# A change to a kernel

A Trainium2 kernel in raw Bass. Each change is traced through the code before it is run; then its result is given, and at the end why.

## The inputs

The reference program's inputs, by name, type and shape:

~~~text
x: float32 [4, 1024, 256]
ctx_1024: float32 [4, 64, 256]
g_xattn: float32 [1]
g_ffn: float32 [1]
L0_xattn_Wq: float32 [256, 256]
L0_xattn_Wk: float32 [256, 256]
L0_xattn_Wv: float32 [256, 256]
L0_xattn_gru_wih: float32 [768, 256]
L0_xattn_gru_whh: float32 [768, 256]
L0_xattn_gru_bih: float32 [768]
L0_xattn_gru_bhh: float32 [768]
L0_xattn_slot_norm_w: float32 [256]
L0_xattn_input_norm_w: float32 [256]
L0_ffn_gate_w: float32 [16, 256]
L0_ffn_up_w: float32 [16, 1024, 256]
L0_ffn_up_b: float32 [16, 1024]
L0_ffn_gw: float32 [16, 1024, 256]
L0_ffn_gb: float32 [16, 1024]
L0_ffn_down_w: float32 [16, 256, 1024]
L0_ffn_down_b: float32 [16, 256]
L0_ffn_sh_gate_w: float32 [512, 256]
L0_ffn_sh_up_w: float32 [512, 256]
L0_ffn_sh_down_w: float32 [256, 512]
~~~

## The kernel

This version passes the check below. Parts that the changes do not touch are left out, as marked.

~~~python
import concourse.bass as bass
from concourse import mybir
from contextlib import ExitStack
F32 = mybir.dt.float32
F32R = mybir.dt.float32r
F16 = mybir.dt.float16
I32 = mybir.dt.int32
U32 = mybir.dt.uint32
ALU = mybir.AluOpType
ACT = mybir.ActivationFunctionType
AX = mybir.AxisListType.X
P = 128
GROUP = 512
BLK = GROUP // P
RSQRT_MAGIC = 0x5F3759DF
class Steps:
    def __init__(self, eng, sem, done=0):
        self.eng, self.sem, self.n = eng, sem, done
    def add(self, ins):
        ins.then_inc(self.sem, 1)
        self.n += 1
    def wait(self):
        self.eng.wait_ge(self.sem, self.n)
    def do(self, ins):
        self.add(ins)
        self.wait()
# ... lines 27 to 33 left out
def flamingo_kernel(nc, x, ctx_tok, tanh_in, wq, wk_t, wv_t, wih_t, whh_t, vectors, gate_t,
                    w_expert, gate_b, up_b, down_b, w_shared, out):
    T, D = x.shape
    M = ctx_tok.shape[0]
    B = 4
    MB = M // B
    KC = D // P
    G = T // GROUP
    PAIRS = B // 2
    GPP = G // PAIRS
# ... lines 44 to 47 left out
    with ExitStack() as whole:
# ... lines 49 to 54 left out
        def sem(name):
            return whole.enter_context(nc.semaphore(name))
# ... lines 57 to 61 left out
        slots = ssb("slots", [P, KC, T])
# ... lines 63 to 123 left out
        with ExitStack() as setup:
# ... lines 125 to 149 left out
            W = 3 * D // 2
# ... lines 151 to 183 left out
            def _(act):
# ... lines 185 to 201 left out
                for k in range(KC):
                    last = nc.scalar.activation(kq_f[:, k, :], bank[:, 0, k * M:(k + 1) * M], ACT.Copy,
                                                scale=scaled_w[:, k:k + 1])
# ... lines 205 to 226 left out
            def _(pool):
# ... lines 228 to 233 left out
                nc.gpsimd.affine_select(out=ident[:, :], in_=ident[:, :], compare_op=ALU.not_equal, fill=1.0,
                                        base=0, pattern=[[-1, P]], channel_multiplier=1).then_inc(c_pool, 1)
# ... lines 236 to 243 left out
                for j in range(GPP):
                    nc.gpsimd.affine_select(out=own_block[:, :, :], in_=own_block[:, :, :], compare_op=ALU.not_equal,
                                            fill=1.0, base=-BLK * j, pattern=[[-1, BLK], [0, P]],
                                            channel_multiplier=1).then_inc(c_pool, 1)
                    n += 1
                    pool.wait_ge(c_pool, n)
                for h in range(2):
                    part = pick_group[:, h, :].rearrange("p (b m) -> p b m", b=2)
                    for sign, base in ((1, -BLK * h), (-1, BLK * h + BLK - 1)):
                        nc.gpsimd.affine_select(out=part, in_=part, compare_op=ALU.is_ge, fill=0.0, base=base,
                                                pattern=[[-sign * 2 * BLK, 2], [0, MB]],
                                                channel_multiplier=sign).then_inc(c_pool, 1)
# ... lines 256 to 258 left out
                nc.gpsimd.tensor_tensor(whh_lo[:, :, :], whh_sb[:, :, :], whh_hi[:, :, :].bitcast(F32),
                                        ALU.subtract).then_inc(p_wlo, 1)
                for b in range(B):
                    lo = (b % 2) * MB
                    pool.wait_ge(a_whi, 2 + b)
                    nc.gpsimd.tensor_tensor(kq_lo[:, :, b, lo:lo + MB], kq_f[:, :, b * MB:(b + 1) * MB],
                                            kq_hi[:, :, b, lo:lo + MB].bitcast(F32), ALU.subtract).then_inc(p_wlo, 1)
# ... lines 266 to 308 left out
            def _(dve):
# ... lines 310 to 318 left out
                nc.vector.tensor_scalar(scaled_w[:, :], vecs[:, 12:14], SCALE, None, ALU.mult).then_inc(v_vec, 1)
# ... lines 320 to 331 left out
                def normalise(g):
                    for t in range(g * BLK, (g + 1) * BLK):
                        nc.vector.tensor_scalar(xs[:, t, :], xs[:, t, :], mv[:, t, 0:1], rstd[:, t:t + 1],
                                                ALU.subtract, ALU.mult).then_inc(n_x, 1)
# ... lines 336 to 342 left out
                for g in range(G1):
                    dve.wait_ge(t_x, g + 1)
                    sl = slice(g * GROUP, (g + 1) * GROUP)
                    nc.vector.tensor_copy(slots[:, :, sl], turn[:, g % 2, :, :]).then_inc(s_s0, 1)
# ... lines 347 to 350 left out
                for b in range(2):
                    dve.wait_ge(a_whi, 1 + B + b + 1)
                    nc.vector.tensor_tensor(vw_lo[rows_of(b), :, :], vw_f[rows_of(b), :, :],
                                            vw_hi[rows_of(b), :, b, :].bitcast(F32), ALU.subtract).then_inc(v_wlo, 1)
                    if b == 0:
                        first_low(dve, G1 - 1)
        with ExitStack() as loop:
# ... lines 358 to 431 left out
            def _(pe):
                def gru_unit(it, pair, g4, c, between=None):
# ... lines 434 to 436 left out
                    half = slice((g4 % 2) * GROUP, (g4 % 2 + 1) * GROUP)
# ... lines 438 to 448 left out
                    def from_attention(out, f, start):
                        cols = slice(f * P, (f + 1) * P)
# ... lines 451 to 480 left out
                def scores(s, pair, split_before):
                    for h in range(2):
                        for part in (s_hi, s_lo):
                            pe.wait_ge(part, split_before + GPP - 1 + h)
# ... lines 485 to 557 left out
            def _(act):
                def gru_unit(it, pair, g4, c, meanwhile=None):
# ... lines 560 to 562 left out
                    nc.scalar.activation(tr[:, c, :], gate_r[:, :], ACT.Tanh, bias=half_b_rz[:, c:c + 1],
                                         scale=0.5).then_inc(a_r, 1)
                    act.wait_ge(m_z, u + 1)
                    nc.scalar.activation(tz[:, c, :], gate_z[:, :], ACT.Tanh, bias=half_b_rz[:, 2 + c:3 + c],
                                         scale=0.5).then_inc(a_z, 1)
                    act.wait_ge(m_h, u + 1)
                    nc.scalar.activation(hb[:, c, :], gate_h[:, :], ACT.Identity, bias=half_b_hn[:, c:c + 1],
                                         scale=0.5).then_inc(a_h, 1)
# ... lines 571 to 574 left out
                def slots_high(it, pair, g4):
                    act.wait_ge(v_new, it * UNITS + (pair * GPP + g4) * 2 + 3)
                    sl = tokens(pair, g4)
                    nc.scalar.activation(slots_hi[:, :, sl], slots[:, :, sl], ACT.Copy).then_inc(s_hi, 1)
                def copy_rms(s, h):
                    act.wait_ge(m_rms, 2 * s + h + 1)
                    nc.scalar.activation(rms_c[:, h, :], rms_b[:, :], ACT.Copy).then_inc(a_rms, 1)
# ... lines 582 to 590 left out
                def attention_hi(s, pair, h):
                    act.wait_ge(v_attn, 2 * s + h + 1)
                    half = slice(h * GROUP, (h + 1) * GROUP)
# ... lines 594 to 628 left out
                for free in (a_r, a_z, a_h):
                    act.sem_inc(free, 1)
# ... lines 631 to 637 left out
                def first_slots(g):
                    sl = slice(g * GROUP, (g + 1) * GROUP)
                    act.wait_ge(t_x, g + 1)
                    nc.scalar.activation(slots[:, :, sl], turn_banks1(g), ACT.Copy).then_inc(s_s0, 1)
# ... lines 642 to 660 left out
            def _(dve):
                def gru_unit(it, pair, g4, c, meanwhile=None):
# ... lines 663 to 666 left out
                    nc.vector.scalar_tensor_tensor(pre[:, :], tr[:, c, :], 1.0, hb[:, c, :], ALU.add,
                                                   ALU.mult).then_inc(v_q, 1)
# ... lines 669 to 674 left out
                    nc.vector.tensor_tensor(dif[:, :], slots[:, c, sl], nn[:, c, :], ALU.subtract).then_inc(v_dif, 1)
                    dve.wait_ge(v_dif, u + 1)
                    dve.wait_ge(a_z, u + 2)
                    nc.vector.scalar_tensor_tensor(dif[:, :], tz[:, c, :], 1.0, dif[:, :], ALU.add,
                                                   ALU.mult).then_inc(v_mix, 1)
# ... lines 680 to 682 left out
                def token_rms(s, pair):
                    dve.wait_ge(s_ss, GPP * (s + 1))
                    cols = slice(pair * GPP * BLK, (pair + 1) * GPP * BLK)
# ... lines 686 to 689 left out
                    def do(ins):
                        n[0] += 1
                        ins.then_inc(v_rms if n[0] < 11 else v_rmsd, 1)
                        if n[0] < 11:
                            dve.wait_ge(v_rms, s * 10 + n[0])
                    rsqrt_steps(nc.vector, do, rms[:, :], ms[:, :], rms_t[:, :])
                    assert n[0] == 11
                def spread_steps(s):
                    dve.wait_ge(m_rmst, s + 1)
                    nc.vector.tensor_tensor(
                        spread[:, :, :], own_block[:, :, :],
                        rms_b[0:GPP * BLK, 0:P].rearrange("p (a q) -> p a q", a=1).to_broadcast([GPP * BLK, BLK, P]),
                        ALU.mult).then_inc(v_diag, 1)
                def scale_scores(s, h):
                    dve.wait_ge(m_score, 2 * s + h + 1)
                    dve.wait_ge(a_rms, 2 * s + h + 1)
                    nc.vector.tensor_tensor(expo[:, h * GROUP:(h + 1) * GROUP], score[:, h, :], rms_c[:, h, :],
                                            ALU.mult).then_inc(v_mul, 1)
                def maximum(s):
                    dve.wait_ge(v_mul, 2 * s + 2)
                    nc.vector.reduce_max(top[:, :], expo[:, :], AX).then_inc(v_top, 1)
                    dve.wait_ge(v_top, s + 1)
                    nc.vector.tensor_scalar(neg_top[:, :], top[:, :], -1.0, None, ALU.mult).then_inc(v_neg, 1)
                def token_sum(s):
# ... lines 714 to 716 left out
                    nc.vector.tensor_scalar(rsum[:, :], half_mask[:, :], rden[:, :], None, ALU.mult).then_inc(v_rsum, 1)
                def half_of(h):
                    return slice(h * GROUP, (h + 1) * GROUP)
                def csum_reciprocal(s, h, part):
                    dve.wait_ge(a_csum, 2 * s + h + 1)
                    cols = slice(part * GROUP // 2, (part + 1) * GROUP // 2)
                    nc.vector.reciprocal(csum_c[:, h, cols], csum_c[:, h, cols]).then_inc(v_rec, 1)
                def attention_half(s, h):
                    dve.wait_ge(v_rec, 4 * s + 2 * h + 2)
                    nc.vector.scalar_tensor_tensor(expo[:, half_of(h)], expo[:, half_of(h)], rden[:, :], csum_c[:, h, :],
                                                   ALU.mult, ALU.mult).then_inc(v_attn, 1)
# ... lines 728 to 735 left out
                def half_iteration(it, pair, softmax):
                    s = 2 * it + pair + 1
                    def last_low():
                        attention_lo(s - 1, pair, 1)
# ... lines 740 to 782 left out
                nc.vector.scalar_tensor_tensor(shift1[:, :], mv1[:, :, 0], -1.0, rstd1[:, :], ALU.mult,
                                               ALU.mult).then_inc(v_sh1, 1)
# ... lines 785 to 791 left out
                for g in range(G1, G):
                    sl = slice(g * GROUP, (g + 1) * GROUP)
                    dve.wait_ge(s_s0, g + 1)
                    if g < G - 1:
                        nc.vector.tensor_copy(slots_hi[:, :, sl], slots[:, :, sl]).then_inc(s_hi, 1)
# ... lines 797 to 803 left out
            def _(pool):
                def multiply(g):
                    sl = slice(g * GROUP, (g + 1) * GROUP)
                    nc.gpsimd.tensor_tensor(square[:, g % 2, :, :], slots[:, :, sl], slots[:, :, sl],
                                            ALU.mult).then_inc(s_sqk, 1)
# ... lines 809 to 814 left out
                with pool.Fori(0, ITERS - 1) as it:
                    for g in range(G):
# ... lines 817 to 824 left out
                        nc.gpsimd.tensor_tensor(slots_lo[:, :, sl], slots[:, :, sl], slots_hi[:, :, sl].bitcast(F32),
                                                ALU.subtract).then_inc(s_lo, 1)
        attention.close()
        E = gate_t.shape[1]
        CAP = -(-T // E) * 2
        WCOL = 6 * P
        FS = w_shared.shape[1]
        FE = w_expert.shape[2]
        HALF_F = FE // 2
        LAG = 2
        G_BIS = G // 2
        ROW = D + E
        BIG = 8192.0
# ... lines 838 to 844 stand in the diff
        hrows = rows[:, 0:D].rearrange("(g b p) d -> g p b d", b=BLK, p=P)
        def right(name, shape, dt=F32):
            return whole.enter_context(nc.sbuf_tensor(name, shape, dt, side="right"))
        raw = right("raw", [P, FE, WCOL])
        idx_all = right("idx_all", [P, E, BLK], U32)
        idx_in = right("idx_in", [P, BLK], U32)
        got = right("got", [P, BLK, ROW])
# ... lines 852 to 854 left out
        with ExitStack() as dense:
            lsb, lps = tensors(dense)
            sg = lsb("sg", [P, GROUP])
            thr = lsb("thr", [P, 1], I32)
            same_e = lsb("same_e", [P, P])
            before = lsb("before", [P, P])
            work = lsb("work", [P, 8, GROUP])
# ... lines 862 to 871 left out
            hid = lsb("hid", [P, 2, GROUP])
            hid_hi = lsb("hid_hi", [P, FS, GROUP], F32R)
            hid_lo = lsb("hid_lo", [P, FS, GROUP], F32R)
# ... lines 875 to 880 left out
            bit = lsb("bit", [P, 1], I32)
            cand = lsb("cand", [P, 1], I32)
            keep = lsb("keep", [P, 1], I32)
            cnt = lsb("cnt", [P, 1])
            score_t = lsb("score_t", [P, GROUP])
            tots = lsb("tots", [P, 4])
# ... lines 887 to 894 stand in the diff
            wide = lps("wide", [P, 4, 512])
            down = lps("down", [P, 2, 512])
            logit = lps("logit", [P, 512])
            small = lps("small", [P, 512])
            above = work[:, 0, :]
            tie = work[:, 1, :]
            count = work[:, 2, :]
            taken = work[:, 3, :]
            slot = work[:, 4, :]
            ones = work[:, 5, :]
            slot_i = work[:, 6, :].bitcast(I32)
# ... lines 906 to 918 stand in the diff
            p2 = sem("p2")
            t_tok, t_h = sem("t_tok"), sem("t_h")
            v2 = sem("v2")
            v_x1, v_st, v_ln, a_norm, v_norm = (sem(n) for n in ("v_x1", "v_st", "v_ln", "a_norm", "v_norm"))
            a_hf, a_hh, h_lo = sem("a_hf"), sem("a_hh"), sem("h_lo")
            v_gw, p_sh, a_sh = sem("v_gw"), sem("p_sh"), sem("a_sh")
            m_log, a_sg, t_score, a_score, w_score = (sem(n) for n in ("m_log", "a_sg", "t_score", "a_score", "w_score"))
            m_g, m_u, a_silu, v_hid, a_hid, p_lo = (sem(n) for n in ("m_g", "m_u", "a_silu", "v_hid", "a_hid", "p_lo"))
# ... lines 927 to 933 stand in the diff
            @block.sync
            def _(sp):
                def load_x(g):
                    if g >= 4:
# ... lines 938 to 948 left out
                sp.dma_start(raw[:, 0:FS, :], w_shared).then_inc(l_sh, 16)
# ... lines 950 to 955 left out
                sp.dma_start(raw[:, 0:HALF_F, :], w_expert[0, :, 0:HALF_F, :]).then_inc(l_w[0], 16)
                sp.wait_ge(a_score, 1)
                srows = rows[:, D:ROW].rearrange("(g c p) e -> c p g e", c=BLK, p=P)
                for c in range(BLK):
                    sp.dma_start(srows[c], score_t[:, c * P:(c + 1) * P].rearrange("p (g e) -> p g e", e=E))\
                        .then_inc(w_score, 16)
                def store_y(g):
# ... lines 963 to 978 stand in the diff
                    sp.wait_ge(w_rows[i], 16 * G // 2)
            def plus_x1(engine, g):
                yv = y[:, :, :].rearrange("p b (k q) -> p k b q", k=KC)
                x1 = slots[:, :, bass.ds(g * GROUP, GROUP)].rearrange("p k (b q) -> p k b q", q=P)
                engine.tensor_tensor(yv, yv, x1, ALU.add).then_inc(p_y, 1)
            @block.gpsimd
            def _(pool):
                def iota_select(dst, src, op, fill, base):
                    nc.gpsimd.affine_select(out=dst[:, :], in_=src[:, :], compare_op=op, fill=fill, base=base,
                                            pattern=[[1, P]], channel_multiplier=-1).then_inc(p2, 1)
                nc.gpsimd.memset(gw_hi[:, :, :].bitcast(F32), 0.0).then_inc(p2, 1)
                nc.gpsimd.memset(gw_lo[:, :, :].bitcast(F32), 0.0).then_inc(p2, 1)
                nc.gpsimd.memset(same_e[:, :], 0.0).then_inc(p2, 1)
                for n in range(1 - G, G):
                    pool.wait_ge(p2, 3 + n + G - 1)
# ... lines 994 to 1004 stand in the diff
                        f = g - 2
                        pool.wait_ge(a_sh, 1)
                        nc.gpsimd.tensor_tensor(sh_lo[:, f, :], raw[:, f, :], sh_hi[:, f, :].bitcast(F32),
                                                ALU.subtract).then_inc(p_sh, 1)
                    sl = slice(g * GROUP, (g + 1) * GROUP)
                    pool.wait_ge(a_hf, g + 1)
                    pool.wait_ge(a_hh, g + 1)
                    nc.gpsimd.tensor_tensor(slots_lo[:, :, sl], h_f[g % 2][:, :, :],
                                            slots_hi[:, :, sl].bitcast(F32), ALU.subtract).then_inc(h_lo, 1)
                def hidden_lo(n, f):
                    pool.wait_ge(a_hid, n + 3)
                    nc.gpsimd.tensor_tensor(hid_lo[:, f % FS, :], hid[:, f % 2, :], hid_hi[:, f % FS, :].bitcast(F32),
                                            ALU.subtract).then_inc(p_lo, 1)
                def add_x1(g):
                    pool.wait_ge(a_y, g + 2)
                    plus_x1(nc.gpsimd, g)
                pool.sem_inc(p_lo, 2)
                for f in range(LAG):
                    hidden_lo(f, f)
                with pool.Fori(0, G - 1) as g:
# ... lines 1025 to 1032 stand in the diff
                    pool.wait_ge(w_rows[i], 16 * G // 2)
                nc.gpsimd.tensor_copy(idx_in[:, :], idx_all[:, 0, :]).then_inc(p_idx, 1)
                pool.wait_ge(p_idx, 1)
                for j in range(BLK):
                    pool.indirect_dma_start(got[:, j, :], None, rows,
# ... lines 1038 to 1042 left out
            def count_mm():
                return nc.tensor.matmul(small[:, 0:1], same_e[:, :], cnt[:, :], start=True, stop=True)
            @block.tensor
            def _(pe):
                def turn_slots(g):
                    if g >= 2:
                        pe.wait_ge(v_x1, g - 1)
                    for b in range(BLK):
                        for k in range(KC):
                            c0 = g * GROUP + b * P
# ... lines 1053 to 1069 left out
                def router(g):
                    pe.wait_ge(h_lo, g + 1)
                    sl = slice(g * GROUP, (g + 1) * GROUP)
                    c0 = P - E - g * E
# ... lines 1074 to 1080 left out
                def into_hidden(n, g, f, between=None):
                    sl = bass.ds(g * GROUP, GROUP)
                    for bank, s_m, s_v, c in ((f % 2, m_g, a_silu, 0), (2 + f % 2, m_u, v_hid, 2)):
                        pe.wait_ge(s_v, n + 1)
                        m = 0
                        for k in range(KC):
                            if c == 2 and k == 1 and between is not None:
                                between()
                            cols = slice((c + k) * P, (c + k + 1) * P)
                            for w, h in ((sh_hi, slots_hi), (sh_hi, slots_lo), (sh_lo, slots_hi)):
                                m += 1
# ... lines 1092 to 1099 stand in the diff
                        tok = slice(b * P, (b + 1) * P)
                        for m, (h, w) in enumerate(((hid_hi, sh_hi), (hid_lo, sh_hi), (hid_hi, sh_lo))):
                            last = nc.tensor.matmul(down[:, b // 2, (b % 2) * D:(b % 2 + 1) * D], h[:, f, tok],
                                                    w[:, f, 4 * P:6 * P], start=(f == 0 and m == 0 and b % 2 == 0),
                                                    stop=(f == FS - 1 and m == 2), skip_group_check=True)
                    last.then_inc(m_dn, 1)
                def body(g, f, between=None):
                    n = g * FS + f
                    into_hidden(n + LAG, g + (f + LAG) // FS, (f + LAG) % FS, between)
                    out_of_hidden(n, g, f)
# ... lines 1110 to 1126 left out
                pe.wait_ge(p2, 3 + 2 * G)
# ... lines 1128 to 1141 left out
                body(G_BIS, 0)
                pe.wait_ge(v_tot, 1)
                nc.tensor.matmul(small[:, 1:2], same_e[:, :], tots[:, 0:1], start=True, stop=True)
                nc.tensor.matmul(small[:, 2:3], before[:, :], tots[:, 1:2], start=True, stop=True).then_inc(m_tot, 1)
                body(G_BIS, 1)
                pe.wait_ge(v_tot, 2)
                nc.tensor.matmul(small[:, 3:4], before[:, :], tots[:, 2:3], start=True, stop=True).then_inc(m_tot, 1)
                body(G_BIS, 2)
                pe.wait_ge(v_slot, 1)
                pe.wait_ge(a_score, 1)
                for c in range(BLK):
# ... lines 1153 to 1173 stand in the diff
                    act.wait_ge(v_ln, g // 2 + 1)
                    if g >= 2:
                        act.wait_ge(w_rows[g % 2], 16 * (g // 2))
                        act.wait_ge(t_h, g - 1)
                    for b in range(BLK):
                        c0 = g * GROUP + b * P
                        i, j = g // 2 % 2, g % 2 * BLK + b
                        last = nc.scalar.activation(hg[:, g % 2, b, :].rearrange("p (k q) -> p k q", k=KC), slots[:, :, c0:c0 + P], ACT.Identity,
                                                    bias=shift2[:, i, j:j + 1], scale=rstd2[:, i, j:j + 1])
                    last.then_inc(a_norm, 1)
                def copy_h(g):
                    act.wait_ge(t_h, g + 1)
                    sl = slice(g * GROUP, (g + 1) * GROUP)
                    if g < G - 2:
                        if g >= 2:
                            act.wait_ge(h_lo, g - 1)
                        nc.scalar.activation(h_f[g % 2][:, :, :], h_banks(g)[:, :, :], ACT.Copy).then_inc(a_hf, 1)
                    nc.scalar.activation(slots_hi[:, :, sl], h_banks(g)[:, :, :], ACT.Copy).then_inc(a_hh, 1)
                def hidden(n, f):
                    act.wait_ge(m_g, n + 1)
                    act.wait_ge(v_hid, n + 1)
                    nc.scalar.activation(silu[:, f % 2, :], wide[:, f % 2, :], ACT.Silu).then_inc(a_silu, 1)
                    act.wait_ge(v_hid, n + 3)
                    act.wait_ge(m_dn, n + 1)
                    nc.scalar.activation(hid_hi[:, f % FS, :], hid[:, f % 2, :], ACT.Copy).then_inc(a_hid, 1)
                def scale_sums(g):
                    act.wait_ge(m_dn, (g + 2) * FS)
                    act.wait_ge(w_y, 16 * g + 1)
# ... lines 1202 to 1212 stand in the diff
                act.wait_ge(l_sh, 16)
                nc.scalar.activation(sh_hi[:, :, :], raw[:, 0:FS, :], ACT.Copy).then_inc(a_sh, 1)
                copy_h(1)
                for g in range(2, G, 2):
# ... lines 1217 to 1222 left out
                act.sem_inc(a_hid, 2)
# ... lines 1224 to 1226 left out
                nc.scalar.activation(sg[:, :], logit[:, :], ACT.Sigmoid).then_inc(a_sg, 1)
                nc.scalar.preload_act_table(ACT.Silu)
                hidden(0, 0)
                act.wait_ge(t_score, 1)
                nc.scalar.activation(score_t[:, :], logit[:, :], ACT.Copy).then_inc(a_score, 1)
                hidden(1, 1)
                with act.Fori(0, G_BIS + 1) as g:
# ... lines 1234 to 1244 stand in the diff
                scale_sums(G - 1)
            @block.vector
            def _(dve):
                st = Steps(dve, v2)
                def add_x(g):
                    sl = slice(g * GROUP, (g + 1) * GROUP)
                    dve.wait_ge(t_tok, g + 1)
                    dve.wait_ge(l_xg[g % 4], 16 * (g // 4 + 1))
                    for k in range(KC):
                        last = nc.vector.scalar_tensor_tensor(
                            slots[:, k, sl].rearrange("p (b q) -> p b q", q=P),
                            turn_banks(g)[:, k, :].rearrange("p (b q) -> p b q", q=P), tanh_g[:, 0:1],
                            x_of(g)[:, :, k * P:(k + 1) * P], ALU.mult, ALU.add)
                    last.then_inc(v_x1, 1)
                def statistics(g, b):
                    if b == 0:
                        dve.wait_ge(v_x1, g + 1)
                    c0 = g * GROUP + b * P
                    nc.vector.bn_stats(stats2[:, g % 2 * BLK + b, :], slots[:, :, c0:c0 + P]).then_inc(v_st, 1)
                def chain(q):
# ... lines 1265 to 1270 left out
                    def do(ins):
                        st.add(ins)
                        st.wait()
                    do(nc.vector.tensor_scalar(var2[:, :], mv2[:, :, 1], LN_EPS, None, ALU.add))
                    rsqrt_steps(nc.vector, do, rstd2[:, q % 2, :], var2[:, :], rtmp2[:, :])
                    nc.vector.scalar_tensor_tensor(shift2[:, q % 2, :], mv2[:, :, 0], -1.0, rstd2[:, q % 2, :], ALU.mult,
                                                   ALU.mult).then_inc(v_ln, 1)
                    dve.wait_ge(v_ln, q + 1)
                for q in range(G // 2):
# ... lines 1280 to 1285 left out
                    if q == 0:
                        dve.wait_ge(l_gw, 16)
                        dve.wait_ge(p2, 2)
                        nc.vector.tensor_copy(gw_hi[:, :, P - E:P], gw_f[:, :, :]).then_inc(v_gw, 1)
                        dve.wait_ge(v_gw, 1)
                        nc.vector.tensor_tensor(gw_lo[:, :, P - E:P], gw_f[:, :, :], gw_hi[:, :, P - E:P].bitcast(F32),
                                                ALU.subtract).then_inc(v_gw, 1)
                for g in (G - 2, G - 1):
                    dve.wait_ge(w_rows[g % 2], 16 * (g // 2))
                    dve.wait_ge(t_h, g - 1)
                    for b in range(BLK):
                        c0 = g * GROUP + b * P
                        i, j = g // 2 % 2, g % 2 * BLK + b
                        last = nc.vector.tensor_scalar(
                            hg[:, g % 2, b, :].rearrange("p (k q) -> p k q", k=KC), slots[:, :, c0:c0 + P],
                            rstd2[:, i, j:j + 1], shift2[:, i, j:j + 1], ALU.mult, ALU.add)
                    last.then_inc(v_norm, 1)
                dve.wait_ge(h_lo, G - 2)
                for g in (G - 2, G - 1):
                    sl = slice(g * GROUP, (g + 1) * GROUP)
                    dve.wait_ge(a_hh, g + 1)
                    nc.vector.tensor_tensor(slots_lo[:, :, sl], h_banks(g)[:, :, :], slots_hi[:, :, sl].bitcast(F32),
                                            ALU.subtract).then_inc(h_lo, 1)
                for i in range(2):
                    dve.wait_ge(w_rows[i], 16 * G // 2)
                dve.wait_ge(t_h, G)
                st.add(nc.vector.memset(ones[:, :], 1.0))
# ... lines 1313 to 1318 stand in the diff
                    dve.wait_ge(v_bis, 3 * u + 1)
                    nc.vector.tensor_scalar(slot[:, :], sg[:, :], cand[:, 0:1].bitcast(F32), 0.0, ALU.is_ge, ALU.add,
                                            accum_out=cnt[:, :]).then_inc(v_cnt, 1)
                def bisect_keep(u):
                    dve.wait_ge(m_cnt, u + 1)
                    nc.vector.tensor_scalar(keep[:, :], small[:, 0:1], float(CAP), -1.0, ALU.is_ge,
                                            ALU.mult).then_inc(v_bis, 1)
                    dve.wait_ge(v_bis, 3 * u + 2)
                    nc.vector.scalar_tensor_tensor(thr[:, :], keep[:, :], bit[:, 0:1], thr[:, :], ALU.bitwise_and,
# ... lines 1328 to 1331 left out
                def hidden(n, f):
                    dve.wait_ge(m_u, n + 1)
                    dve.wait_ge(a_silu, n + 3)
                    dve.wait_ge(a_hid, n + 1)
                    dve.wait_ge(p_lo, n + 1)
                    nc.vector.tensor_tensor(hid[:, f % 2, :], silu[:, f % 2, :], wide[:, 2 + f % 2, :],
                                            ALU.mult).then_inc(v_hid, 1)
# ... lines 1339 to 1364 left out
                st.do(nc.vector.tensor_copy(tots[:, 2:3], count[:, GROUP - 1:GROUP]))
                dve.sem_inc(v_tot, 1)
                hidden(n + 1, 1)
                dve.wait_ge(m_tot, 2)
                st.do(nc.vector.tensor_scalar(offs[:, 2:3], small[:, 3:4], -1.0 - BIG, None, ALU.add))
                st.do(nc.vector.scalar_tensor_tensor(slot[:, :], count[:, :], offs[:, 2:3], taken[:, :], ALU.add,
                                                     ALU.mult))
                nc.vector.tensor_scalar(slot[:, :], slot[:, :], BIG, None, ALU.add).then_inc(v_slot, 1)
                hidden(n + 2, 2)
                dve.wait_ge(t_slot, 1)
                st.do(nc.vector.tensor_copy(slot_i[:, :], logit[:, :]))
                st.add(nc.vector.tensor_scalar(hi_i[:, :], slot_i[:, :], 4, None, ALU.logical_shift_right))
                st.do(nc.vector.tensor_scalar(lo_i[:, :], slot_i[:, :], BW - 1, None, ALU.bitwise_and))
# ... lines 1378 to 1404 stand in the diff
        RING = 4
        AHEAD = 5
        with ExitStack() as experts:
            lsb, lps = tensors(experts)
            w_hi = lsb("w_hi", [P, FE, WCOL], F32R)
            w_lo = lsb("w_lo", [P, FE, WCOL], F32R)
            b_gate = lsb("b_gate", [P, E, FE])
            b_up = lsb("b_up", [P, E, FE])
            b_down = lsb("b_down", [P, E, D])
# ... lines 1414 to 1431 left out
            k_g, k_u, k_silu, k_hid, k_hi, k_lo, k_dn = (sem(f"k_{n}") for n in ("g", "u", "silu", "hid", "hi", "lo", "dn"))
# ... lines 1433 to 1437 left out
            def _(sp):
# ... lines 1439 to 1442 left out
                with sp.Fori(0, E - 1) as e:
                    for h in range(2):
                        sp.wait_ge(a_w, e * FE + (h + 1) * HALF_F)
                        sp.wait_ge(v_w, e * FE + (h + 1) * HALF_F)
# ... lines 1447 to 1485 left out
            def _(pe):
# ... lines 1487 to 1493 left out
                def into_hidden(e, f):
# ... lines 1495 to 1497 left out
                    for bank, free, done, c in ((egate, k_silu, k_g, 0), (eup, k_hid, k_u, 2)):
                        pe.wait_ge(free, n + 1)
# ... lines 1500 to 1506 left out
                def out_of_hidden(e, f):
                    n = e * FE + f
                    pe.wait_ge(k_lo, n + 1)
                    if f == 0:
                        pe.wait_ge(k_out, BLK * e + 1)
                    for j in range(BLK):
                        tok = slice(j * P, (j + 1) * P)
                        for m, (h, w) in enumerate(((eh_hi, w_hi), (eh_lo, w_hi), (eh_hi, w_lo))):
                            last = nc.tensor.matmul(edown[:, j // 2, (j % 2) * D:(j % 2 + 1) * D], h[:, f % RING, tok],
                                                    w[:, f, 4 * P:6 * P], start=(f == 0 and m == 0 and j % 2 == 0),
                                                    stop=(f == FE - 1 and m == 2), skip_group_check=True)
                    last.then_inc(k_dn, 1)
# ... lines 1519 to 1529 left out
                pe.sem_inc(k_dn, FE)
# ... lines 1531 to 1535 left out
            def _(act):
                def split(e, f):
                    if f % HALF_F == 0:
                        act.wait_ge(l_w[f // HALF_F], 16 * (e + 1))
                    act.wait_ge(k_dn, e * FE + f + 1)
                    nc.scalar.activation(w_hi[:, f, :], raw[:, f, :], ACT.Copy).then_inc(a_w, 1)
                def rows_hi(e):
                    act.wait_ge(t_xt, e + 1)
                    nc.scalar.activation(xt_hi[:, :, :], exps[:, :, :], ACT.Copy).then_inc(a_xt, 1)
                def expert(e, more):
                    for f in range(FE):
# ... lines 1547 to 1557 left out
                        act.wait_ge(k_dn, n + 1 + FE - RING)
                        nc.scalar.activation(eh_hi[:, f % RING, :], ehid[:, f % 2, :], ACT.Copy).then_inc(k_hi, 1)
# ... lines 1560 to 1573 left out
            def _(dve):
                def split(e, f):
                    dve.wait_ge(a_w, e * FE + f + 1)
                    nc.vector.tensor_tensor(w_lo[:, f, :], raw[:, f, :], w_hi[:, f, :].bitcast(F32),
                                            ALU.subtract).then_inc(v_w, 1)
                def rows_lo(e):
                    dve.wait_ge(a_xt, e + 1)
                    nc.vector.tensor_tensor(xt_lo[:, :, :], exps[:, :, :], xt_hi[:, :, :].bitcast(F32),
                                            ALU.subtract).then_inc(v_xt, 1)
                def take_scores(e, first=False):
                    if not first:
                        dve.wait_ge(k_yo, e)
                    nc.vector.tensor_scalar(weight[:, :, :], got[:, :, bass.ds(D + e, 1)], tanh_g[:, 1:2], None,
                                            ALU.mult).then_inc(v_wt, 1)
                def results(e, more):
# ... lines 1589 to 1592 left out
                    def scale(j):
                        return nc.vector.tensor_scalar(yo[:, j, :], yo[:, j, :], weight[:, j, :], None, ALU.mult)
                    dve.wait_ge(k_dn, (e + 2) * FE)
# ... lines 1596 to 1604 left out
                    else:
                        add_bias(0)
                        for j in range(BLK):
# ... lines 1608 to 1610 left out
                            scale(j).then_inc(k_yo, 1)
                def expert(e, more):
                    for f in range(FE):
# ... lines 1614 to 1617 left out
                        nc.vector.scalar_tensor_tensor(
                            ehid[:, f % 2, :], eup[:, f % 2, :], b_up[:, bass.ds(e, 1), f:f + 1].rearrange("p a b -> p (a b)"),
                            esilu[:, f % 2, :], ALU.add, ALU.mult).then_inc(k_hid, 1)
# ... lines 1621 to 1625 left out
                        nc.vector.tensor_tensor(eh_lo[:, f % RING, :], ehid[:, f % 2, :],
                                                eh_hi[:, f % RING, :].bitcast(F32), ALU.subtract).then_inc(k_lo, 1)
# ... lines 1628 to 1693 left out
~~~

## The check

Each version is built for the chip and then run in the instruction-level simulator with its race detector on. The run must end, and the outputs must be finite and agree with the reference within bounds. A version can fail by a data race, a semaphore race, a deadlock, NaN or inf, wrong values, a read of memory that it has not written, or a refusal by the build. The simulator fills memory that was never written with NaN and refuses most reads of bytes that still belong to an earlier tile. The race detector takes semaphore waits and drains, with what follows from them, as order. Queue order serves between TensorE's matmuls and transposes, except in the row-tile case below; on another engine it does not order a compute instruction's write after an earlier compute instruction's read, whatever the distance. It also counts as data races, when nothing orders them, two engines on one PSUM bank and 32-partition quadrant, reads included; two matmuls from different row tiles of one tiling mode into one bank and quadrant; and two Pool instructions in which different Q7 cores both read or both write the same 16 partitions, the cores being counted from each operand's start partition. A wait on an engine's compute instruction covers its earlier compute instructions. Most reads of SBUF or PSUM bytes last written under another tensor's name are refused, padding included.

## Change 1, to the kernel above

~~~diff
--- before.py
+++ after.py
@@ -838,7 +838,9 @@
         HALF_T = T // 2
         AW, BW = 32, 16
         W = BLK * G
-        HOT = W // (2 * FS)
+        HALVES = 2
+        HW = W // HALVES
+        HC = HW * E
         assert G * E == P and CAP == AW * BW and 2 * FS * G_BIS >= 30 and E % BLK == 0 and FS == BLK == 4
         rows = nc.dram_tensor("token_rows", (T, ROW), F32, kind="Internal").ap()
         ids = nc.dram_tensor("token_ids", (E, CAP), U32, kind="Internal").ap()
@@ -887,8 +889,11 @@
             offs = lsb("offs", [P, 4])
             hi_f = lsb("hi_f", [P, GROUP], F16)
             lo_f = lsb("lo_f", [P, GROUP], F16)
-            iota_i = lsb("iota_i", [P, AW], I32)
-            iota_f = lsb("iota_f", [P, AW], F16)
+            tok_h = lsb("tok_h", [P, W, E], F16)
+            part_i = lsb("part_i", [P, 1], I32)
+            part_f = lsb("part_f", [P, 1])
+            four_i = lsb("four_i", [P, BW, BLK], I32)
+            own_e = lsb("own_e", [P, BW, BLK])
             tok_i = lsb("tok_i", [P, W], I32)
             tok_f = lsb("tok_f", [P, W])
             ids_sb = lsb("ids_sb", [P, E // BLK, BW], U32)
@@ -906,13 +911,20 @@
             hi_i = work[:, 7, :].bitcast(I32)
             lo_i = work[:, 0, :].bitcast(I32)
             h_f = (silu, hid)
-            hot_b = work[:, :, :].rearrange("p a b -> p (a b)").bitcast(F16).rearrange("p (w e b) -> p w (e b)", e=E, b=BW)
-            HOT_F = HOT * E * AW // 2
-            free = [got[:, :, :].rearrange("p b c -> p (b c)")]
-            free += [raw[:, HALF_F:FE, :].rearrange("p f c -> p (f c)")[:, i * HOT_F:] for i in range(3)]
-            free += [slots[:, k, i * HOT_F:] for k in range(KC) for i in range(G_BIS * GROUP // HOT_F)]
-            hot_a = [part[:, 0:HOT_F].bitcast(F16).rearrange("p (w e a) -> p w (e a)", e=E, a=AW) for part in free]
-            assert len(hot_a) * HOT == W
+            flat_raw = raw[:, HALF_F:FE, :].rearrange("p f c -> p (f c)")
+            flat_got = got[:, :, :].rearrange("p b c -> p (b c)")
+            diag = sg[:, 0:E * BW].rearrange("p (q b e) -> p q b e", b=BW, e=BLK)
+            ids_f = sg[:, E * BW:E * BW + E // BLK * BW].rearrange("p (q b) -> p q b", b=BW)
+            QS = E // BLK
+            def digits(part, n):
+                return part.bitcast(F16).rearrange("p (w q n e) -> p (w q) n e", q=QS, n=n, e=BLK)
+            HOT_A, HOT_B = HC * AW // 2, HC * BW // 2
+            HOT_K = HOT_A // KC
+            hot_a0 = digits(work[:, :, :].rearrange("p a b -> p (a b)"), AW)
+            hot_a1 = slots[:, :, 0:HOT_K].bitcast(F16).rearrange("p k (w n e) -> p k w n e", n=AW, e=BLK)
+            hot_b0 = digits(flat_raw[:, 0:HOT_B], BW)
+            hot_b1 = (digits(flat_raw[:, HOT_B:HOT_B + HOT_B // 2], BW), digits(flat_got[:, 0:HOT_B // 2], BW))
+            assert HOT_B * 3 // 2 <= HALF_F * WCOL and HOT_B // 2 <= BLK * ROW and HOT_K <= G_BIS * GROUP
             l_sh, l_gw = sem("l_sh"), sem("l_gw")
             l_xg = [sem(f"l_xg{i}") for i in range(4)]
             w_rows = [sem(f"w_rows{i}") for i in range(2)]
@@ -927,7 +939,8 @@
             m_dn, a_y, p_y = sem("m_dn"), sem("a_y"), sem("p_y")
             v_cnt, m_cnt, v_bis, v_bit = sem("v_cnt"), sem("m_cnt"), sem("v_bis"), sem("v_bit")
             v_tot, m_tot, v_slot, t_slot = sem("v_tot"), sem("m_tot"), sem("v_slot"), sem("t_slot")
-            v_hot, a_hot, m_ids, v_ids, w_ids = (sem(n) for n in ("v_hot", "a_hot", "m_ids", "v_ids", "w_ids"))
+            v_one, v_hot, m_ids, v_ids, w_ids = (sem(n) for n in ("v_one", "v_hot", "m_ids", "v_ids", "w_ids"))
+            v_lo = sem("v_lo")
             block = dense.enter_context(nc.Block())
             def x_of(g):
                 return x_pairs[g // 2 % 2][:, g % 2, :, :]
@@ -963,16 +976,17 @@
                     sp.wait_ge(p_y, g + 1)
                     sp.dma_start(out[bass.ds(g * GROUP, GROUP), :].rearrange("(b p) d -> p b d", p=P),
                                  y[:, :, :]).then_inc(w_y, 16)
-                with sp.Fori(0, G - 1) as g:
+                with sp.Fori(0, G - 2) as g:
                     store_y(g)
                 sp.wait_ge(v_ids, 1)
-                idv = ids.rearrange("(q f) (a b) -> f a q b", f=BLK, b=BW)
-                for f in range(BLK):
-                    sp.dma_start(idv[f], ids_sb[f * AW:(f + 1) * AW, :, :]).then_inc(w_ids, 16)
-                sp.wait_ge(w_ids, 16 * BLK)
+                idv = ids.rearrange("(q f) (a b) -> a f q b", f=BLK, b=BW)
+                for q in range(E // BLK):
+                    sp.dma_start(idv[:, :, q, :], ids_sb[:, q, :]).then_inc(w_ids, 16)
+                sp.wait_ge(w_ids, 16 * E // BLK)
                 sp.dma_start(idx_all[:, :, :], ids.rearrange("e (p j) -> p e j", j=BLK)).then_inc(l_idx, 16)
-                sp.wait_ge(m_ids, 1)
+                sp.wait_ge(m_ids, HALVES)
                 sp.dma_start(raw[:, HALF_F:FE, :], w_expert[0, :, HALF_F:FE, :]).then_inc(l_w[1], 16)
+                store_y(G - 2)
                 store_y(G - 1)
                 sp.wait_ge(w_score, 16 * BLK)
                 for i in range(2):
@@ -994,11 +1008,11 @@
                     iota_select(same_e, same_e, ALU.not_equal, 1.0, -E * n)
                 pool.wait_ge(p2, 3 + 2 * G - 1)
                 iota_select(before, same_e, ALU.is_ge, 0.0, -1)
-                nc.gpsimd.iota(iota_i[:, :], pattern=[[1, AW]], base=0, channel_multiplier=0).then_inc(p2, 1)
+                nc.gpsimd.iota(part_i[:, :], pattern=[[0, 1]], base=0, channel_multiplier=1).then_inc(p2, 1)
+                nc.gpsimd.iota(four_i[:, :, :], pattern=[[0, BW], [1, BLK]], base=0, channel_multiplier=0).then_inc(p2, 1)
                 nc.gpsimd.iota(tok_i[:, :], pattern=[[P, BLK], [GROUP, G]], base=-HALF_T,
                                channel_multiplier=1).then_inc(p2, 1)
-                pool.wait_ge(p2, 3 + 2 * G + 2)
-                nc.gpsimd.tensor_copy(iota_f[:, :], iota_i[:, :]).then_inc(p2, 1)
+                pool.wait_ge(p2, 3 + 2 * G + 3)
                 nc.gpsimd.tensor_copy(tok_f[:, :], tok_i[:, :]).then_inc(p2, 1)
                 for g in range(G - 2):
                     if g >= 2:
@@ -1025,8 +1039,6 @@
                     for f in range(FS):
                         hidden_lo(g * FS + f + LAG, f + LAG)
                     add_x1(g)
-                for f in range(FS - LAG):
-                    hidden_lo((G - 1) * FS + f + LAG, f + LAG)
                 pool.wait_ge(l_idx, 16)
                 pool.wait_ge(w_score, 16 * BLK)
                 for i in range(2):
@@ -1092,8 +1104,8 @@
                                 last = nc.tensor.matmul(wide[:, bank, :], w[:, f, cols], h[:, k, sl],
                                                         start=(m == 1), stop=(m == 3 * KC))
                         last.then_inc(s_m, 1)
-                def out_of_hidden(n, g, f):
-                    pe.wait_ge(p_lo, n + 3)
+                def out_of_hidden(n, g, f, low=None):
+                    pe.wait_ge(*((p_lo, n + 3) if low is None else low))
                     if f == 0:
                         pe.wait_ge(a_y, g + 1)
                     for b in range(BLK):
@@ -1153,21 +1165,33 @@
                     last = nc.tensor.transpose(logit[:, c * P:(c + 1) * P], slot[:, c * P:(c + 1) * P], ident[:, :])
                 last.then_inc(t_slot, 1)
                 body(G_BIS, 3)
+                def token_ids(i):
+                    pe.wait_ge(v_hot, i + 1)
+                    for q in range(E // BLK):
+                        for w in range(HW):
+                            wq = w * QS + q
+                            if i == 0:
+                                hot_a, hot_b = hot_a0[:, wq], hot_b0[:, wq]
+                            else:
+                                half = HW * QS // 2
+                                hot_a, hot_b = hot_a1[:, wq // half, wq % half], hot_b1[wq // half][:, wq % half]
+                            last = nc.tensor.matmul(small[:, q * BW * BLK:(q + 1) * BW * BLK],
+                                                    hot_a.rearrange("p a e -> p (a e)"),
+                                                    hot_b.rearrange("p b e -> p (b e)"),
+                                                    start=(i == 0 and q == 0 and w == 0),
+                                                    stop=(i == HALVES - 1 and w == HW - 1), skip_group_check=True)
+                    last.then_inc(m_ids, 1)
                 for g in range(G_BIS + 1, G - 1):
                     for f in range(FS):
                         body(g, f)
+                        if (g, f) == (G - 3, FS - 1):
+                            token_ids(0)
+                        if (g, f) == (G - 2, FS - 2):
+                            token_ids(1)
                 body(G - 1, 0)
-                pe.wait_ge(a_hot, W)
-                for q in range(E // BLK):
-                    for w in range(W):
-                        last = nc.tensor.matmul(small[:, q * BLK * BW:(q + 1) * BLK * BW],
-                                                hot_a[w // HOT][:, w % HOT, q * P:(q + 1) * P],
-                                                hot_b[:, w, q * BLK * BW:(q + 1) * BLK * BW],
-                                                start=(w == 0), stop=(w == W - 1))
-                last.then_inc(m_ids, 1)
                 body(G - 1, 1)
                 for f in range(FS - LAG, FS):
-                    out_of_hidden((G - 1) * FS + f, G - 1, f)
+                    out_of_hidden((G - 1) * FS + f, G - 1, f, (v_lo, f - (FS - LAG) + 1))
             @block.scalar
             def _(act):
                 def normalise(g):
@@ -1202,11 +1226,6 @@
                     nc.scalar.activation(y[:, :, :].rearrange("p b d -> p (b d)"),
                                          down[:, :, :].rearrange("p a c -> p (a c)"), ACT.Copy,
                                          scale=tanh_g[:, 1:2]).then_inc(a_y, 1)
-                def token_numbers(i):
-                    act.wait_ge(v_hot, 2 * (i + 1))
-                    for w in range(i * HOT, (i + 1) * HOT):
-                        nc.scalar.activation(hot_b[:, w, :], hot_b[:, w, :], ACT.Copy,
-                                             scale=tok_f[:, w:w + 1]).then_inc(a_hot, 1)
                 normalise(0)
                 normalise(1)
                 copy_h(0)
@@ -1234,11 +1253,9 @@
                     for f in range(FS):
                         hidden(g * FS + f + LAG, f + LAG)
                     scale_sums(g)
-                act.wait_ge(p2, 3 + 2 * G + 4)
                 for g in range(G_BIS + 1, G - 1):
                     for f in range(FS):
                         hidden(g * FS + f + LAG, f + LAG)
-                        token_numbers((g - G_BIS - 1) * FS + f)
                     scale_sums(g)
                 hidden(G * FS - 2, FS - 2)
                 hidden(G * FS - 1, FS - 1)
@@ -1313,6 +1330,13 @@
                 st.add(nc.vector.memset(thr[:, :], 0))
                 st.do(nc.vector.memset(bit[:, :], 1 << 29))
                 dve.sem_inc(v_hid, 2)
+                dve.wait_ge(p2, 3 + 2 * G + 4)
+                st.add(nc.vector.tensor_copy(own_e[:, :, :], four_i[:, :, :]))
+                st.do(nc.vector.tensor_scalar(part_i[:, :], part_i[:, :], BLK - 1, None, ALU.bitwise_and))
+                st.do(nc.vector.tensor_copy(part_f[:, :], part_i[:, :]))
+                st.add(nc.vector.tensor_scalar(own_e[:, :, :], own_e[:, :, :], part_f[:, :], None, ALU.is_equal))
+                st.add(nc.vector.tensor_copy(
+                    tok_h[:, :, :], tok_f[:, :].rearrange("p (w a) -> p w a", a=1).to_broadcast([P, W, E])))
                 dve.wait_ge(a_sg, 1)
                 def bisect_count(u):
                     nc.vector.tensor_scalar(cand[:, :], bit[:, :], thr[:, 0:1], None, ALU.bitwise_or).then_inc(v_bis, 1)
@@ -1378,27 +1402,56 @@
                 st.add(nc.vector.tensor_copy(hi_f[:, :], hi_i[:, :]))
                 st.do(nc.vector.tensor_copy(lo_f[:, :], lo_i[:, :]))
                 hidden(n + 3, 3)
-                dve.wait_ge(p2, 3 + 2 * G + 4)
                 dve.wait_ge(p_y, G_BIS)
-                for i in range(W // HOT):
-                    ws = slice(i * HOT * E, (i + 1) * HOT * E)
-                    for hot, dig, width in ((hot_b[:, i * HOT:(i + 1) * HOT, :], lo_f, BW),
-                                            (hot_a[i][:, :, :], hi_f, AW)):
-                        nc.vector.tensor_tensor(
-                            hot.rearrange("p w (e a) -> p (w e) a", e=E),
-                            dig[:, ws].rearrange("p (t a) -> p t a", a=1).to_broadcast([P, HOT * E, width]),
-                            iota_f[:, 0:width].rearrange("p (a w) -> p a w", a=1).to_broadcast([P, HOT * E, width]),
-                            ALU.is_equal).then_inc(v_hot, 1)
-                    hidden(n + 4 + i, i % FS)
+                def planes_a(i, part):
+                    ws = slice(i * HC, (i + 1) * HC)
+                    for a in range(part * AW // 2, (part + 1) * AW // 2):
+                        if i == 0:
+                            nc.vector.tensor_scalar(hot_a0[:, :, a, :], hi_f[:, ws].rearrange("p (w e) -> p w e", e=BLK),
+                                                    float(a), None, ALU.is_equal)
+                        else:
+                            nc.vector.tensor_scalar(hot_a1[:, :, :, a, :],
+                                                    hi_f[:, ws].rearrange("p (k w e) -> p k w e", k=KC, e=BLK),
+                                                    float(a), None, ALU.is_equal)
+                def planes_b(i):
+                    parts = (hot_b0,) if i == 0 else hot_b1
+                    cols = HC // len(parts)
+                    for b in range(BW):
+                        for j, part in enumerate(parts):
+                            ws = slice(i * HC + j * cols, i * HC + (j + 1) * cols)
+                            last = nc.vector.tensor_scalar(part[:, :, b, :],
+                                                           lo_f[:, ws].rearrange("p (w e) -> p w e", e=BLK),
+                                                           float(b), None, ALU.is_equal)
+                    last.then_inc(v_one, 1)
+                    dve.wait_ge(v_one, i + 1)
+                    for j, part in enumerate(parts):
+                        c0 = i * HC + j * cols
+                        tok = tok_h[:, :, :].rearrange("p w e -> p (w e)")[:, c0:c0 + cols]
+                        tok = tok.rearrange("p (w a e) -> p w a e", a=1, e=BLK).to_broadcast([P, cols // BLK, BW, BLK])
+                        last = nc.vector.tensor_tensor(part, part, tok, ALU.mult)
+                    last.then_inc(v_hot, 1)
+                for i in range(HALVES):
+                    for part in range(2):
+                        planes_a(i, part)
+                        hidden(n + 4 + 3 * i + part, (3 * i + part) % FS)
+                    planes_b(i)
+                    hidden(n + 6 + 3 * i, (3 * i + 2) % FS)
+                hidden(n + 10, 2)
+                dve.wait_ge(m_ids, HALVES)
+                st.do(nc.vector.tensor_tensor(
+                    diag[:, :, :, :], small[:, 0:E * BW].rearrange("p (q b e) -> p q b e", b=BW, e=BLK),
+                    own_e[:, :, :].rearrange("p (a b) e -> p a b e", a=1).to_broadcast([P, E // BLK, BW, BLK]), ALU.mult))
+                st.do(nc.vector.reduce_sum(ids_f[:, :, :], diag[:, :, :, :], AX))
+                nc.vector.tensor_scalar(ids_sb[:, :, :], ids_f[:, :, :], float(HALF_T), None, ALU.add).then_inc(v_ids, 1)
+                hidden(n + 11, 3)
+                def last_low(n, f):
+                    dve.wait_ge(a_hid, n + 3)
+                    nc.vector.tensor_tensor(hid_lo[:, f % FS, :], hid[:, f % 2, :], hid_hi[:, f % FS, :].bitcast(F32),
+                                            ALU.subtract).then_inc(v_lo, 1)
                 hidden(G * FS - 2, FS - 2)
-                dve.wait_ge(m_ids, 1)
-                for f in range(BLK):
-                    pr = slice(f * AW, (f + 1) * AW)
-                    last = nc.vector.tensor_scalar(
-                        ids_sb[pr, :, :], small[pr, 0:E * BW].rearrange("p (q f b) -> p q f b", f=BLK, b=BW)[:, :, f, :],
-                        float(HALF_T), None, ALU.add)
-                last.then_inc(v_ids, 1)
+                last_low(G * FS - 2, FS - 2)
                 hidden(G * FS - 1, FS - 1)
+                last_low(G * FS - 1, FS - 1)
                 dve.wait_ge(a_y, G + 1)
                 plus_x1(nc.vector, G - 1)
         state.close()
~~~

### Trace

1. The hunks, in order:
 - Constants: `HOT` goes; `HALVES`, `HW`, `HC` arrive.
 - Tensors: `iota_i` and `iota_f` go; `tok_h`, `part_i`, `part_f`, `four_i`, `own_e` arrive.
 - Views: one-hot planes in `work`, `slots`, upper `raw` and `got`; `diag` and `ids_f` in `sg`.
 - Semaphores: `a_hot` goes; `v_one` and `v_lo` arrive.
 - SP: loop to G-2, ids stored per q, `m_ids` wait at `HALVES`, `store_y(G - 2)` moved later.
 - Pool: three iotas, one copy, last two `hidden_lo` removed.
 - PE: `token_ids` in two halves into `small`; `out_of_hidden` gets `low`.
 - ACT: `token_numbers` and its `p2` wait removed.
 - DVE: constant setup, plane construction, diagonal extraction, `last_low`.

2. Sizes. `G * E == P`, T = 512G and CAP = 2T/E = 512 give E=16, G=8, T=4096, W=32, G_BIS=4. So HW=16, HC=256, QS=4. D is 256, since `down` and `vecs` index two chunks, and ROW=272. HOT_A = 256*32/2 = 4096 words, exactly `work`. HOT_K = 2048 words in each k, exactly slots groups 0..3. HOT_B = 2048: `hot_b0` takes raw words 0..2047, and `hot_b1` takes raw 2048..3071 plus got 0..1023 of 1088. The old code used 3*1024 words of the same raw half, so it holds 3072. No views overlap.

3. View shapes. `hot_a0` is [128,64,32,4] in F16, and `hot_a1` is [128,2,32,32,4]. A `hot_b1` part has 2048 F16 elements, or [128,32,16,4]. In planes_a(1), the output `[:, :, :, a, :]` is [128,2,32,4] and `hi_f[:,256:512]` divides the same way. In planes_b(1), cols=128 gives 32x4, with column starts 256 and 384. On PE, half=32: wq=0 takes k 0 item 0, wq=31 takes k 0 item 31, wq=32 takes k 1 item 0, and wq=63 takes k 1 item 31. All match. `(a e)` merges at strides 4 and 1.

4. Does the digit order fit? A `hi_f` column is w*16+e with e=4q+e', hence (w q) e'. `tok_h` has the same (w e) order. The output row is a*4+e and the column is q*64+b*4+e'. Only e=e' is wanted, and `own_e` is 1 where e' equals p & 3. Other entries are finite and are multiplied by zero. Tokens lie in -2048..2047, exact in F16. An unselected token has slot BIG, so its high digit is 512 and matches no a below 32. Values close.

5. PSUM bits. In `token_ids`, only `start=(i == 0 and q == 0 and w == 0)` clears. The Trainium skill's PSUM page says the start matmul clears the whole bank over the written quadrants and a later one overwrites where the bit is clear. M is 128, so all quadrants are cleared. Column sets q=1..3 begin with clear bits and overwrite; i=1 then accumulates. Does anything else start in `small` between the halves? The bodies there write `wide` and `down` only. The last DVE read, `small[:, 3:4]`, precedes `v_slot`, which PE awaited. The DVE `diag` read waits `m_ids` at 2, and PE does not write the bank afterwards. No collision.

6. Pool counts: 3 memsets + 15 selects + `before` = 3+2G, three iotas make +3, the wait is at +3, and `tok_f` makes +4. DVE waits for +4. Pool reaches this before its `a_hf` loop, so there is no cycle. `own_e` is copied with `st.add` and the following `st.do(part_i)` wait covers it; `part_f` has its own wait before use as a pointer scalar. `tok_h` completes under later `st.do` waits. Every new tensor is written before it is read. Bitwise-and on int32 repeats the `lo_i` form.

7. Overwritten regions. Can planes_a(0) clobber a live `hi_i` or `lo_i`? Both F16 copies are covered by `st.do(nc.vector.tensor_copy(lo_f...))`. Transposes read `slot`, and `t_slot` was awaited. For `slots`, `dve.wait_ge(p_y, G_BIS)` proves that Pool has finished adding groups 0..3; later Pool reads start at column 2048. `sg` is last needed by selection in the printed lines, before `v_slot`; `diag` is written much later on the same engine, behind waits. Some selection lines are left out.

8. Plane ordering. Planes have no increments except the last, yet `v_one` is awaited before the in-place multiply, and a wait covers earlier DVE instructions. `v_hot` on the last multiply covers planes_a and both parts for PE. The multiply's operands are all SBUF, [.,64,16,4] against stride-0 in the 16 dimension: at most three free dimensions, as the layout permits. `diag` has one PSUM tensor input, which VectorE may take.

9. DVE unit sequence: n+11 must be 29, so n=18. The calls go 22,23,24,25,26,27,28,29,30,31. Their f arguments 0,1,2,3,0,1,2,3,2,3 keep the parity of n. No unit is lost.

10. First handoff. PE finishes body 23, then waits `v_hot`>=1. DVE produces it after hidden(23), before hidden(24). Hidden(23) needs into_hidden(23), done in body 21. It closes. Second: PE waits `v_hot`>=2 after body 26; DVE provides it after hidden(26), before hidden(27). Then DVE waits `m_ids`>=2 after hidden(28), which needs into_hidden(28), issued in body 26 before token_ids(1). PE does not need hidden(28) before that. No cycle.

11. SP. Stores 0..5 run, then `v_ids`. Scale_sums(6) needs store 5 only; scale_sums(7) needs store 6. `v_ids` comes before hidden(29) and depends on neither store 6 nor `a_y` 8. The raw load after `m_ids`>=2 overwrites planes no longer read; the `got` gathers follow `l_idx`, hence `v_ids`, hence `m_ids`. `w_ids` reaches 64 = 16*E/BLK.

12. The ids DMA pairs destination [32,4,16] with source [128,16]. The order a,f,b agrees with p=4a+f, and the SBUF partition is dim 0. The a and f strides in DRAM are 16 and 512, so they cannot merge. Does the builder accept unequal ranks with equal counts? The Trainium skill does not say; this stays a small refusal risk.

13. Tail low parts. Pool ends with hidden_lo(29), p_lo=2+30=32. PE out 28 needs 31 and out 29 needs 32; DVE hidden(31) needs 32. All are met. PE then uses `(v_lo, 1)` and `(v_lo, 2)`. For last_low(30), `a_hid`>=33 follows ACT's `m_dn`>=31, which is out 26 with the FS preload implied by `(g + 2) * FS`. That orders both PE's read and Pool's write of hid_lo slot 2 before DVE's write. Slot 3 likewise through out 27. ACT silu(31) needs into_hidden(31), issued in body 29, whose waits are already reachable. No hang.

14. Removed ACT block: its `v_hot` and `p2` waits and the PE `a_hot` wait left together. Space: 192 bytes of data go and 1024+4+4+256+256 come, about 1.35 KB net before padding; the total cannot be formed. Semaphores grow by one.

15. Weighing: no fault follows from the printed lines. The riskiest new access is planes_a(1) over `slots`, closed by `dve.wait_ge(p_y, G_BIS)`. Remaining doubt is the unequal-rank DMA and space. The forecast is a pass.

Verdict before the run: it passes the check (chance of passing: 80 in 100).

### Result

The version passed the check. It also gave the right result on a Trainium2 chip.

## Why change 1 passed

A near version failed with a semaphore race:

~~~text
SemaphoreRace: DVE (I-5450) increments semaphore 212:p_lo from 32 to 33 and is not ordered after PE (I-4488)'s wait for it >= 32, which can be met by Pool (I-3496) (incremented it to 32) and also by this update: on hardware the wait may pass after either.
~~~

From that version to this one:

~~~diff
--- before.py
+++ after.py
@@ -941,4 +941,5 @@
             v_tot, m_tot, v_slot, t_slot = sem("v_tot"), sem("m_tot"), sem("v_slot"), sem("t_slot")
             v_one, v_hot, m_ids, v_ids, w_ids = (sem(n) for n in ("v_one", "v_hot", "m_ids", "v_ids", "w_ids"))
+            v_lo = sem("v_lo")
             block = dense.enter_context(nc.Block())
             def x_of(g):
@@ -1104,6 +1105,6 @@
                                                         start=(m == 1), stop=(m == 3 * KC))
                         last.then_inc(s_m, 1)
-                def out_of_hidden(n, g, f):
-                    pe.wait_ge(p_lo, n + 3)
+                def out_of_hidden(n, g, f, low=None):
+                    pe.wait_ge(*((p_lo, n + 3) if low is None else low))
                     if f == 0:
                         pe.wait_ge(a_y, g + 1)
@@ -1191,5 +1192,5 @@
                 body(G - 1, 1)
                 for f in range(FS - LAG, FS):
-                    out_of_hidden((G - 1) * FS + f, G - 1, f)
+                    out_of_hidden((G - 1) * FS + f, G - 1, f, (v_lo, f - (FS - LAG) + 1))
             @block.scalar
             def _(act):
@@ -1447,5 +1448,5 @@
                     dve.wait_ge(a_hid, n + 3)
                     nc.vector.tensor_tensor(hid_lo[:, f % FS, :], hid[:, f % 2, :], hid_hi[:, f % FS, :].bitcast(F32),
-                                            ALU.subtract).then_inc(p_lo, 1)
+                                            ALU.subtract).then_inc(v_lo, 1)
                 hidden(G * FS - 2, FS - 2)
                 last_low(G * FS - 2, FS - 2)
~~~

The easiest place to break was the last two hidden units, whose low parts move from Pool to DVE. Pool now ends with `hidden_lo` of unit 29, bringing `p_lo` to 2 + 30 = 32, and PE's `out_of_hidden` of unit 29 waits for that 32. DVE's `last_low` of unit 30 waits only `a_hid` >= 33. Behind it ACT waited `m_dn` >= 31, which with the preload of `FS` (inferred from the `scale_sums` wait) means output unit 26. Nothing puts PE's wait for unit 29, or Pool's increment to 32, before DVE's increment.

In the near version that increment went to `p_lo`. The message reports the race: DVE raises `p_lo` from 32 to 33 unordered with PE's wait for 32, which Pool's increment or this one can meet.

Here `last_low` increments `v_lo`, and the last two outputs wait `(v_lo, f - (FS - LAG) + 1)`, that is 1 and 2. Only DVE increments `v_lo` and only Pool carries `p_lo` through its printed unit increments, so each wait has one meeting. Data order also holds: `a_hid` >= 33 follows the end of output 26, the earlier user of `hid_lo` slot 2.

The trace in hindsight. The forecast was right. Step 13 decided it: its counts 32, 31, 32 and 33 recompute correctly, and it follows the handoff to `(v_lo, 1)` and `(v_lo, 2)`. It tested that handoff for hangs and for data order, but did not ask whether PE's wait for 32 could be met by another engine's increment, the hazard that the separate semaphore removes. Step 7 rested partly on left-out selection lines for `sg`, and step 13 on an inferred preload of `m_dn`. The result settles the open doubts of steps 12 and 14: the build accepted the ids DMA with its unequal ranks, and the space sufficed.

To carry over. When the last items of a stream move to another engine, check whether its increments are ordered, for every wait on the old engine's count, after that wait or after the increments that it counted. If they are ordered after neither, a separate semaphore for the moved items, with the consumer's last waits switched to it, keeps each wait to one producer.
